# A change to a kernel

A Trainium2 kernel in raw Bass. Each change is traced through the code before it is run; then its result is given, and at the end why.

## The inputs

From the reference program:

~~~python
kernel_name = 'mk_sandwich_d1_jaxref_r8_7fdab2'
_drawn_inputs = setup_inputs
def setup_inputs(seed: int=0):
    np.random.seed(seed)
    _w = jnp.asarray
    def _L0_attn_setup():
        import jax, jax.numpy as jnp
        import numpy as np
        B, T, C, R = (8, 128, 128, 64)
        EPS = 1e-05
        key = jax.random.key(seed)
        ks = jax.random.split(key, 8)
        x = jax.random.normal(ks[0], (B, T, C), dtype=jnp.float32)
        W_attn = jax.random.normal(ks[1], (3 * C, C), dtype=jnp.float32) * 0.02
        W_proj = jax.random.normal(ks[2], (C, C), dtype=jnp.float32) * 0.02
        lora_attn_A = jax.random.normal(ks[3], (C, R), dtype=jnp.float32) * 0.02
        lora_attn_B = jax.random.normal(ks[4], (R, 3 * C), dtype=jnp.float32) * 0.02
        lora_proj_A = jax.random.normal(ks[5], (C, R), dtype=jnp.float32) * 0.02
        lora_proj_B = jax.random.normal(ks[6], (R, C), dtype=jnp.float32) * 0.02
        bn_gamma = jnp.ones((3 * C,), dtype=jnp.float32)
        bn_beta = jnp.zeros((3 * C,), dtype=jnp.float32)
        return {'x': x, 'W_attn': W_attn, 'W_proj': W_proj, 'lora_attn_A': lora_attn_A, 'lora_attn_B': lora_attn_B, 'lora_proj_A': lora_proj_A, 'lora_proj_B': lora_proj_B, 'bn_gamma': bn_gamma, 'bn_beta': bn_beta}
    _L0_attn_in = _L0_attn_setup()
    def _L0_ffn_setup():
        import jax, jax.numpy as jnp
        import numpy as np
        E = 16
        F_C = 2.0
        D = 128
        I = 4 * D
        IS = 2 * D
        B, S = (4, 128)
        key = jax.random.key(seed)
        ks = jax.random.split(key, 8)
        w = 0.02
        return {'hidden_states': jax.random.normal(ks[0], (B, S, D), dtype=jnp.float32), 'gate_w': jax.random.normal(ks[1], (E, D), dtype=jnp.float32) * w, 'Wg': jax.random.normal(ks[2], (E, I, D), dtype=jnp.float32) * w, 'Wu': jax.random.normal(ks[3], (E, I, D), dtype=jnp.float32) * w, 'Wd': jax.random.normal(ks[4], (E, D, I), dtype=jnp.float32) * w, 'Sg': jax.random.normal(ks[5], (IS, D), dtype=jnp.float32) * w, 'Su': jax.random.normal(ks[6], (IS, D), dtype=jnp.float32) * w, 'Sd': jax.random.normal(ks[7], (D, IS), dtype=jnp.float32) * w}
    _L0_ffn_in = _L0_ffn_setup()
    _d = {'L0_attn_x': _L0_attn_in['x'], 'L0_attn_W_attn': _L0_attn_in['W_attn'], 'L0_attn_W_proj': _L0_attn_in['W_proj'], 'L0_attn_lora_attn_A': _L0_attn_in['lora_attn_A'], 'L0_attn_lora_attn_B': _L0_attn_in['lora_attn_B'], 'L0_attn_lora_proj_A': _L0_attn_in['lora_proj_A'], 'L0_attn_lora_proj_B': _L0_attn_in['lora_proj_B'], 'L0_attn_bn_gamma': _L0_attn_in['bn_gamma'], 'L0_attn_bn_beta': _L0_attn_in['bn_beta'], 'L0_ffn_gate_w': _L0_ffn_in['gate_w'], 'L0_ffn_Wg': _L0_ffn_in['Wg'], 'L0_ffn_Wu': _L0_ffn_in['Wu'], 'L0_ffn_Wd': _L0_ffn_in['Wd'], 'L0_ffn_Sg': _L0_ffn_in['Sg'], 'L0_ffn_Su': _L0_ffn_in['Su'], 'L0_ffn_Sd': _L0_ffn_in['Sd']}
    _x0 = _d['L0_attn_x']
    _d['L0_attn_x'] = jax.random.normal(jax.random.fold_in(jax.random.key(seed), 1), (16, 256, 128), dtype=_x0.dtype)
    del _x0
    return _d
def setup_inputs(seed=0):
    import zlib
    import numpy as np
    out = dict(_drawn_inputs(seed))
    spreads = {'L0_attn_bn_gamma': (1.0, 0.2), 'L0_attn_bn_beta': (0.0, 0.1)}
    factors = {}
    for name, (base, spread) in spreads.items():
        noise = np.random.default_rng([zlib.crc32(name.encode()), seed]).standard_normal(out[name].shape)
        drawn = base * np.exp(spread * noise) if base else spread * noise
        out[name] = jnp.asarray(drawn.astype(out[name].dtype))
    for name, factor in factors.items():
        out[name] = (out[name] * factor).astype(out[name].dtype)
    return out
~~~

## The kernel

This version passes the check below. Parts that the changes do not touch are left out, as marked.

~~~python
from contextlib import ExitStack
import concourse.bass as bass
from concourse import mybir
F32 = mybir.dt.float32
BF16 = mybir.dt.bfloat16
F16 = mybir.dt.float16
I32 = mybir.dt.int32
ALU = mybir.AluOpType
ACT = mybir.ActivationFunctionType
AX = mybir.AxisListType.X
P = 128
EPS = 1e-5
MASKED = -1.0e30
ds = bass.ds
def pipeline(eng, body, steps, lo, hi, turn=2):
    for n in range(lo):
        body(n // turn, n % turn)
    with eng.Fori(lo // turn, hi // turn) as h:
        for k in range(turn):
            body(h, k)
    for n in range(hi, steps):
        body(n // turn, n % turn)
def stage(h, k, behind, count, turn=2):
    n = turn * h + k - behind
    if isinstance(n, int) and not 0 <= n < count:
        return None
    return n, h + (k - behind) // turn, (k - behind) % turn
def need(eng, semaphore, value):
    if not isinstance(value, int) or value > 0:
        eng.wait_ge(semaphore, value)
def build(nc, x, low_rank_in, attn_w_in, ffn_w_in, w_experts, out):
    TOK = x.shape[0]
    D = x.shape[1]
    NT = TOK // P
    B = TOK // 256
    R = low_rank_in.shape[0]
    E = w_experts.shape[0]
    CAP = TOK * 2 // E
    NS = CAP // P
    IC = w_experts.shape[2] // (3 * P)
    GU = 2 * IC * P
    SC = (ffn_w_in.shape[1] - E) // (3 * P)
    NG = TOK // 512
    NCH = TOK // P
    ROW = D + E
    DIGITS = 15
    FOUR_BIT = 21
    LEFT = (2 * DIGITS - 2 - FOUR_BIT) // 2 + 1
    UPPER = DIGITS - 8
    SIGNED = 3
    UP64 = 2.0 ** 64
    SCALE = float(D) ** -0.5
    W_UP = 64.0
    XB, OB, AHEAD = 4, 4, 4
    assert D == P and CAP == 512 and E * 8 == P and NCH * E == 512 and NG * 2 == DIGITS + 1
    table = nc.dram_tensor("token_table", [TOK, ROW], F32, kind="Internal").ap()
    SHARES = ((0, 2, 4, 6, 8, 10, 12, 14), (1, 3, 5, 7, 9, 11, 13, 15))
    NPL = len(SHARES)
    planes = [nc.dram_tensor(f"ffn_plane{m}", [TOK, D], F32, kind="Internal").ap() for m in range(NPL)]
    def plane_of(n):
        return [m for m in range(NPL) if n in SHARES[m]][0]
    def opens(n):
        return n == SHARES[plane_of(n)][0]
    def written_before(n):
        share = SHARES[plane_of(n)]
        return share[share.index(n) - 1]
    def closing(m):
        return SHARES[m][-1]
    with ExitStack() as ctx:
        def sb(name, shape, dt=F32):
            return ctx.enter_context(nc.sbuf_tensor(name, shape, dt))
        def sem(name):
            return ctx.enter_context(nc.semaphore(name))
        bank = [ctx.enter_context(nc.psum_tensor(f"bank{i}", [P, 512], F32)) for i in range(8)]
        x_sb = sb("x_sb", [P, NT, D])
        xT = sb("xT", [P, TOK])
        ident = sb("ident", [P, P])
        ident16 = sb("ident16", [P, P], BF16)
        causal = sb("causal", [P, 384], BF16)
        ones16 = sb("ones16", [P, P], F16)
        before = sb("before", [P, P], F16)
# ... lines 82 to 190 left out
        early = sb("early", [P, 4 * SC, 512])
        sgelu, sup = early[:, 0:SC, :], early[:, SC:2 * SC, :]
        shid = early[:, 2 * SC:4 * SC, :].rearrange("p (k c) n -> p k c n", k=2)
        hsum = xn[:, :, :, :].rearrange("p g i d -> p (g i d)")[:, 0:TOK].rearrange("p (t d) -> p t d", d=D)
        arrived = [xT[:, :].rearrange("p (t d) -> p t d", d=D),
                   early[:, :, :].rearrange("p c n -> p (c n)").rearrange("p (t d) -> p t d", d=D)]
# ... lines 197 to 273 left out
        sh_out_copied = sem("sh_out_copied")
        zeros_set = sem("zeros_set")
        zeroed = sem("zeroed")
        plane_loaded = [[sem(f"plane_loaded{i}_{seg}") for seg in range(4)] for i in range(2)]
        plane_added = sem("plane_added")
        place_step = sem("place_step")
        places_ready = sem("places_ready")
# ... lines 281 to 301 left out
        tail_done = sem("tail_done")
        tail_scaled = sem("tail_scaled")
        eo_scaled = sem("eo_scaled")
        scattered = [sem(f"scattered{i}") for i in range(OB)]
        sum_loaded = [sem(f"sum_loaded{i}") for i in range(4)]
        fin_step = sem("fin_step")
        fin_var = sem("fin_var")
        fin_pow = sem("fin_pow")
        fin_shift = sem("fin_shift")
        fin_normed = sem("fin_normed")
        fin_ready_pool = sem("fin_ready_pool")
        fin_ready_dve = sem("fin_ready_dve")
        stored = sem("stored")
        PER_MAX, PER_IDX = 2, 3
        PLACES = 4
        FIRST, PER = 12, 3
        SOFT = ((0, 3 * NT // 4), (3 * NT // 4, NT))
        SOFT_STEP = B + 3
        A_STEPS, A_LO, A_HI = B + 7, 8, B - 2
        def expert(n):
            return n if 0 <= n < E else None
        x_v = x.rearrange("(t q) d -> q t d", q=P)
        out_v = out.rearrange("(t q) d -> q t d", q=P)
        planes_v = [a.rearrange("(q t) d -> q t d", q=P) for a in planes]
        table_v = table.rearrange("(t q) r -> q t r", q=P)
        zeros = hid[:, 0, 0:2, :].rearrange("p c n -> p (c n)")
        LAST = ((0, 4), (4, 12), (12, 20), (20, 28), (28, 32))
        LAST_LOADS = ((0, 4), (4, 12), (12, 20), (20, 32))
        ON_DVE = (1, 5, 9, 13, 15)
        def normed(g, i, width):
            return xn[:, ds(g, 1), i, 0:width].rearrange("p a d -> p (a d)")
        block = ctx.enter_context(nc.Block())
        @block.sync
        def _(sp):
            for g in range(NG):
                if g >= 4:
                    sp.wait_ge(x_loaded[g % 4], 16 * (g // 4))
                sp.dma_start(x_sb[:, 4 * g:4 * g + 4, :], x_v[:, 4 * g:4 * g + 4, :]).then_inc(x_loaded[g % 4], 16)
            for e in range(2):
                sp.dma_start(w_gu[:, e, :], w_experts[e, :, 0:GU]).then_inc(gu_loaded[e], 16)
            for e in range(2):
                sp.dma_start(w_down[:, e, :], w_experts[e, :, GU:]).then_inc(down_loaded[e], 16)
            def load_now(n, k):
                need(sp, vals_done, n - 1)
                sp.dma_start(xT_now[:, k, :], xT[:, ds(256 * n, 256)]).then_inc(xT_now_loaded[k], 16)
            def body(h, k):
                if s := stage(h, k, -1, B):
                    load_now(s[0], s[2])
                if s := stage(h, k, 4, B):
                    n, _, kk = s
                    sp.wait_ge(xr_ready, n + 1)
                    sp.dma_start(table_v[:, ds(2 * n, 2), 0:D], xr[:, kk, :, :]).then_inc(xr_stored[kk], 16)
                if s := stage(h, k, 5, B):
                    n, _, kk = s
                    sp.wait_ge(xrT_ready, n + 1)
                    sp.dma_start(xT[:, ds(256 * n, 256)], xrT[:, kk, :]).then_inc(xrT_kept[kk], 16)
            def zero(m, lo, hi):
                rows = planes[m].rearrange("(q r) d -> q (r d)", q=P).rearrange("q (b n) -> q b n", n=1024)
                sp.dma_start(rows[:, lo:hi, :], zeros.unsqueeze(1).to_broadcast([P, hi - lo, 1024])).then_inc(zeroed, 16)
            sp.wait_ge(xT_ready, NG)
            load_now(0, 0)
            pipeline(sp, body, A_STEPS, A_LO, A_HI)
            for p in range(2):
                sp.wait_ge(soft_dve[p], 5)
            sp.dma_start(table_v[:, :, D:ROW], score[:, :, :]).then_inc(score_stored, 16)
            sp.wait_ge(score_stored, 16)
            sp.dma_start(chunked[:, :, :],
                         table.rearrange("(p j) r -> p j r", j=32)[:, :, D:ROW]).then_inc(chunks_loaded, 16)
            sp.wait_ge(zeros_set, 1)
            for m in range(NPL):
                for b in range(2):
                    zero(m, 2 * b, 2 * b + 2)
            def load_plane(m):
                n, k = closing(m), m % 2
                sp.wait_ge(scattered[n % OB], 16 * NS * (n // OB + 1))
                need(sp, plane_added, 4 * (m - 1))
                for seg in range(4):
                    t = slice(8 * seg, 8 * seg + 8)
                    sp.dma_start(arrived[k][:, t, :], planes_v[m][:, t, :]).then_inc(plane_loaded[k][seg], 16)
            for e in range(2, E + 1):
                if e < E:
                    sp.wait_ge(gu_hi_ready, e - 1)
                    sp.wait_ge(gu_lo_ready, e - 1)
                    sp.dma_start(w_gu[:, e % 2, :], w_experts[e, :, 0:GU]).then_inc(gu_loaded[e % 2], 16)
                if e > 2:
                    sp.wait_ge(eo_done, e - 2)
                    sp.dma_start(w_down[:, (e - 1) % 2, :], w_experts[e - 1, :, GU:]).then_inc(down_loaded[(e - 1) % 2], 16)
                for m in range(NPL - 1):
                    if e == closing(m) + 6:
                        load_plane(m)
            for m in range(NPL - 1):
                if closing(m) + 6 > E:
                    load_plane(m)
            sp.wait_ge(scattered[(E - 1) % OB], 16 * NS * (E // OB))
            sp.wait_ge(plane_added, 4 * (NPL - 2))
            for i, (lo, hi) in enumerate(LAST_LOADS):
                sp.dma_start(arrived[(NPL - 1) % 2][:, lo:hi, :], planes_v[NPL - 1][:, lo:hi, :]).then_inc(sum_loaded[i], 16)
            for g in range(NG):
                on_dve = sum(p < 2 * g + 2 for p in ON_DVE)
                sp.wait_ge(fin_ready_pool, 2 * g + 2 - on_dve)
                need(sp, fin_ready_dve, on_dve)
                sp.dma_start(out_v[:, 4 * g:4 * g + 4, :], x_sb[:, 4 * g:4 * g + 4, :]).then_inc(stored, 16)
            sp.wait_ge(stored, 16 * NG)
        @block.gpsimd
        def _(pool):
            done = [0]
            def step(ins):
                done[0] += 1
                ins.then_inc(consts_step, 1)
                pool.wait_ge(consts_step, done[0])
            def diagonal(tile, value, base, fill_where=ALU.not_equal):
                return nc.gpsimd.affine_select(out=tile, in_=tile, compare_op=fill_where, fill=value, base=base,
                                               pattern=[[-1, tile.shape[-1]]], channel_multiplier=1)
            step(nc.gpsimd.memset(neg_half[:], -0.5))
            step(nc.gpsimd.memset(ident[:], 0.0))
            step(diagonal(ident[:, :], 1.0, 0))
            step(nc.gpsimd.tensor_copy(ident16[:], ident[:]))
            step(nc.gpsimd.memset(causal[:], 0.0))
            for lo in (0, 256):
# ... lines 421 to 424 left out
            def first(h, k):
                if s := stage(h, k, 0, NG):
                    g = s[0]
                    pool.wait_ge(ln1_var, g + 1)
                    need(pool, ln1_done_act, 2 * (g - 1))
                    nc.gpsimd.tensor_tensor(rstd[:, k, :], veps[:, k, :], neg_half[:, 0:4],
                                            ALU.pow).then_inc(ln1_rstd, 1)
# ... lines 432 to 463 left out
            def body(h, k):
# ... lines 465 to 472 left out
                if s := stage(h, k, 4, B):
# ... lines 474 to 477 left out
                    nc.gpsimd.tensor_tensor(xr[:, kk, :, :], x_sb[:, ds(2 * n, 2), :],
                                            mv2[:, 1 - kk, :, 0:1].to_broadcast([P, 2, D]),
                                            ALU.subtract).then_inc(xr_less_mean, 1)
                    pool.wait_ge(xr_less_mean, n + 1)
                    pool.wait_ge(norm_pow, n + 2)
                    nc.gpsimd.tensor_tensor(xr[:, kk, :, :], xr[:, kk, :, :],
                                            rstd2[:, 1 - kk, 2:4].unsqueeze(2).to_broadcast([P, 2, D]),
                                            ALU.mult).then_inc(xr_ready, 1)
                if s := stage(h, k, 2, B + 2):
# ... lines 487 to 508 left out
            def gather(n):
                k = n % XB
                pool.wait_ge(idx_step, PER_IDX * (n + 1))
                if n >= XB:
                    pool.wait_ge(xg_turned, n - XB + 1)
                    pool.wait_ge(kept, n - XB + 1)
                pool.sem_inc(pool_waited, 1)
                for t in range(NS):
                    nc.gpsimd.indirect_dma_start(
                        out=xg[:, k, t, :], out_offset=None, in_=table[:, :],
                        in_offset=bass.IndirectOffsetOnAxis(ap=idx[:, n, t:t + 1], axis=0)).then_inc(gathered[k], 16)
            def scatter(n):
                k = n % OB
                if n == 0:
                    pool.wait_ge(zeroed, 32 * NPL)
                if n % PLACES == 0:
                    pool.wait_ge(places_ready, n // PLACES + 1)
# ... lines 526 to 531 left out
                for t in range(NS):
                    if n == E - 1:
                        pool.wait_ge(tail_scaled, t + 1)
                    nc.gpsimd.indirect_dma_start(
                        out=planes[plane_of(n)][:, :],
                        out_offset=bass.IndirectOffsetOnAxis(ap=place[:, n, t:t + 1], axis=0),
                        in_=eo[:, k, t, :], in_offset=None,
                        compute_op=ALU.bypass if opens(n) else ALU.add).then_inc(scattered[k], 16)
            for b in range(2):
                pool.wait_ge(xr_stored[b], 16 * (B // 2))
# ... lines 542 to 548 left out
            def last_pow(n):
                lo, hi = LAST[n]
                pool.wait_ge(fin_var, n + 1)
                nc.gpsimd.tensor_tensor(fin_rstd[:, lo:hi], fin_veps[:, lo:hi], neg_half[:, 0:hi - lo],
                                        ALU.pow).then_inc(fin_pow, 1)
            def last_adds(n):
                lo, hi = LAST[n]
                for p in range(lo // 2, hi // 2):
                    if p not in ON_DVE:
                        pool.wait_ge(fin_normed, 2 * p + 2)
                        t = slice(2 * p, 2 * p + 2)
                        nc.gpsimd.tensor_tensor(x_sb[:, t, :], x_sb[:, t, :], hsum[:, t, :],
                                                ALU.add).then_inc(fin_ready_pool, 1)
# ... lines 562 to 567 left out
        def _(pe):
            pe.wait_ge(consts_ready, 1)
            def prepare(part):
                if part == 0:
                    pe.wait_ge(attn_loaded, 16 * 2)
                    nc.tensor.matmul(bank[3][:, 0:384], ident[:, :], wa[:, :], start=True, stop=False)
                    nc.tensor.matmul(bank[3][:, 0:384], aat[:, :], ab[:, :], start=False, stop=True).then_inc(prep_pe, 1)
                    nc.tensor.matmul(bank[4][:, 0:D], ident[:, :], wp[:, :], start=True, stop=False)
                    nc.tensor.matmul(bank[4][:, 0:D], pat[:, :], pb[:, :], start=False, stop=True).then_inc(prep_pe, 1)
                elif part == 1:
                    pe.wait_ge(prep_act, 2)
# ... lines 579 to 581 left out
                    last.then_inc(prep_pe, 1)
                    nc.tensor.transpose(bank[6][:, 0:P], wmp[:, :], ident[:, :]).then_inc(prep_pe, 1)
                else:
                    pe.wait_ge(prep_act, 4)
# ... lines 586 to 630 left out
            def body(h, k):
                s0, s1, s2 = stage(h, k, 0, B), stage(h, k, 1, B), stage(h, k, 2, B)
                if s0:
# ... lines 634 to 639 left out
                    nc.tensor.matmul(sp_bank[:, P:384], zT[:, kk, P:256], xT[:, ds(256 * n, 256)],
                                     start=False, stop=True).then_inc(scores_done, 1)
                if s2:
                    n, _, kk = s2
# ... lines 644 to 649 left out
                    nc.tensor.matmul(bank[5 + kk][:, P:256], probsT[:, kk, 256:384], vals[:, kk, P:256],
                                     start=False, stop=True).then_inc(f_done, 1)
                if s1:
                    n, _, kk = s1
# ... lines 654 to 694 left out
            def turn_queries(n):
                need(pe, z_copied, n)
                need(pe, xrT_ready, n - 6)
                nc.tensor.matmul(bank[0][:, 0:256], mix[:, :], xT[:, ds(256 * n, 256)],
                                 start=True, stop=True).then_inc(z_done, 1)
# ... lines 700 to 712 left out
            def out_half(g, a):
                if a == 0:
                    pe.wait_ge(sh_hid, SC * (g + 1))
                    need(pe, sh_out_copied, g)
                for j in range(2 * a, 2 * a + 2):
                    for c in range(SC):
                        last = nc.tensor.matmul(bank[5][:, j * D:(j + 1) * D],
                                                shid[:, g % 2, c, j * P:(j + 1) * P], sd[:, c, :],
                                                start=c == 0, stop=c == SC - 1)
                if a == 1:
                    last.then_inc(sh_out_done, 1)
            def sum_counts(i):
                pe.wait_ge(counted, i + 1)
                if i >= SIGNED:
                    pe.wait_ge(counted_act, i - SIGNED + 1)
                nc.tensor.matmul(bank[6][:, 0:7], same_expert[:, :], count[:, :],
                                 start=True, stop=True).then_inc(counts_summed, 1)
            def shared(g):
                for c in range(SC):
                    if SC * g + c == DIGITS:
                        pe.wait_ge(rank_dve, 1)
                        nc.tensor.transpose(bank[0][:, 0:E], least_wide[0:E, :], ident[0:E, 0:E]).then_inc(rank_pe, 1)
                    if g < NG:
                        cols = slice(512 * g, 512 * g + 512)
# ... lines 737 to 753 left out
            pe.wait_ge(rank_dve, 11)
            base_wide = chunk_base[:, :].unsqueeze(2).to_broadcast([P, E, 32])
            for i, a in enumerate((above_sum[:, :, :], equal_taken[:, :, :], base_wide)):
                last = nc.tensor.matmul(bank[0][:, :].rearrange("p (e j) -> p e j", j=32), differ[:, :], a,
# ... lines 758 to 764 left out
            def look_up(n):
                pe.wait_ge(started_ready, n + 1)
                if n >= 1:
                    pe.wait_ge(idx_step, PER_IDX * n)
                for t in range(NS):
                    last = nc.tensor.matmul(bank[0][:, t * 33:t * 33 + 33], started[:, n % 2, t * P:(t + 1) * P],
                                            rank_steps[:, n, :], start=True, stop=True)
                last.then_inc(looked_up, 1)
            def turn_tokens(n):
                k = n % XB
                pe.wait_ge(gathered[k], 16 * NS * (n // XB + 1))
                if n >= 1:
                    pe.wait_ge(xgT_lo_ready, n)
                for t in range(NS):
                    last = nc.tensor.transpose(bank[1][:, t * P:(t + 1) * P], xg[:, k, t, 0:D], ident[:, :])
                last.then_inc(xg_turned, 1)
            def product(dst, k, c):
                cols = slice(c * P, (c + 1) * P)
                nc.tensor.matmul(dst, w_gu_hi[:, k, cols], xgT_hi[:, k, :], start=True, stop=False)
                nc.tensor.matmul(dst, w_gu_hi[:, k, cols], xgT_lo[:, k, :], start=False, stop=False)
                return nc.tensor.matmul(dst, w_gu_lo[:, k, cols], xgT_hi[:, k, :], start=False, stop=True)
            def gate_up(n, c):
                if c == 0:
                    pe.wait_ge(gu_lo_ready, n + 1)
                    pe.wait_ge(gu_hi_ready, n + 1)
                    pe.wait_ge(xgT_hi_ready, n + 1)
                    pe.wait_ge(xgT_lo_ready, n + 1)
                need(pe, gelu_done, IC * n + c - 1)
                product(bank[2 + c % 2][:, :], n % 2, c).then_inc(gate_done, 1)
                need(pe, hid_done, IC * n + c - 1)
                product(bank[4 + c % 2][:, :], n % 2, IC + c).then_inc(up_done, 1)
            def down(n):
# ... lines 797 to 801 left out
                for t in range(NS):
                    made = bank[2 + t][:, 0:D] if tail else bank[6 + k][:, t * D:(t + 1) * D]
                    for c in range(IC):
                        last = nc.tensor.matmul(made, hid[:, k, c, t * P:(t + 1) * P],
# ... lines 806 to 816 left out
                    gate_up(n, 0)
                if n >= 1:
                    down(n - 1)
                if n < E:
                    gate_up(n, 1)
                if n + 1 < E:
                    turn_tokens(n + 1)
                if n < E:
                    gate_up(n, 2)
                if n + AHEAD + 1 < E:
                    look_up(n + AHEAD + 1)
                if n < E:
                    gate_up(n, 3)
            pe.wait_ge(eo_scaled, E - 1)
            pe.wait_ge(tail_scaled, NS)
            def sum_before(b):
                if b % 2 == 0:
                    pe.wait_ge(plane_added, 4 * (NPL - 2) + b // 2 + 1)
                nc.tensor.matmul(bank[b][:, :], ident[:, :], hsum[:, 4 * b:4 * b + 4, :], start=True, stop=False)
            for b in range(4):
                sum_before(b)
            for i, (lo, hi) in enumerate(LAST_LOADS):
                pe.wait_ge(sum_loaded[i], 16)
                for b in range(lo // 4, hi // 4):
                    nc.tensor.matmul(bank[b][:, :], ident[:, :], arrived[(NPL - 1) % 2][:, 4 * b:4 * b + 4, :],
                                     start=False, stop=True).then_inc(summed, 1)
                    if b + 4 < 8:
                        sum_before(b + 4)
        @block.scalar
        def _(act):
            act.dma_start(low_rank[:, :], low_rank_in).then_inc(attn_loaded, 16)
            act.dma_start(attn_w[:, :], attn_w_in).then_inc(attn_loaded, 16)
            act.dma_start(ffn_w[:, :], ffn_w_in).then_inc(ffn_loaded, 16)
            def prepare(part):
                if part == 0:
                    act.wait_ge(prep_pe, 2)
                    nc.scalar.activation(wm_raw[:, :], bank[3][:, 0:384], ACT.Copy).then_inc(prep_act, 1)
                    nc.scalar.activation(wmp[:, :], bank[4][:, 0:D], ACT.Copy).then_inc(prep_act, 1)
                elif part == 1:
                    act.wait_ge(prep_pe, 4)
                    nc.scalar.activation(wmT[:, :].rearrange("p (r k) -> p k r", k=3),
                                         bank[5][:, 0:384].rearrange("p (k r) -> p k r", k=3),
                                         ACT.Copy).then_inc(prep_act, 1)
                    nc.scalar.activation(wmpT[:, :], bank[6][:, 0:P], ACT.Copy).then_inc(prep_act, 1)
                else:
                    act.wait_ge(prep_pe, 6)
                    nc.scalar.activation(wn[:, :, :], bank[3][:, 0:384].rearrange("p (k r) -> p k r", k=3),
# ... lines 864 to 917 left out
            def soft_exponents(p):
                act.wait_ge(soft_dve[p], 2)
                lo, hi = SOFT[p]
                nc.scalar.activation(logit[:, lo:hi, :], logit[:, lo:hi, :], ACT.Exp).then_inc(soft_exp[p], 1)
            def copy_queries(n, k):
                act.wait_ge(z_done, n + 1)
                need(act, scores_done, n - 1)
                nc.scalar.activation(zT[:, k, :], bank[0][:, 0:256], ACT.Identity,
                                     bias=mix_bias[:, 0:1]).then_inc(z_copied, 1)
# ... lines 927 to 932 left out
            def count_signs(i):
                k = i % 2
                act.wait_ge(search_step, FIRST + PER * i)
                nc.scalar.activation(below[:, :], cand[:, k, 3:4].bitcast(F32), ACT.Copy, scale=UP64).then_inc(below_ready, 1)
                act.wait_ge(below_ready, i - SIGNED + 1)
                nc.scalar.activation(signs[:, :], by_expert[:, :], ACT.Sign, bias=below[:, 0:1],
                                     scale=UP64 * (1.0 - 2.0 ** -24), accum_out=count[:, 2:3]).then_inc(counted_act, 1)
            def shared(g):
# ... lines 941 to 949 left out
                if g >= 1:
                    act.wait_ge(sh_out_done, g)
                    nc.scalar.activation(hsum[:, 4 * (g - 1):4 * g, :], bank[5][:, :].rearrange("p (j d) -> p j d", d=D),
                                         ACT.Copy).then_inc(sh_out_copied, 1)
            for g in range(NG):
                shared(g)
            def weights_hi(n):
                k = n % 2
                act.wait_ge(gu_loaded[k], 16 * (n // 2 + 1))
                need(act, up_done, IC * (n - 1))
                nc.scalar.activation(w_gu_hi[:, k, :], w_gu[:, k, :], ACT.Copy, scale=W_UP).then_inc(gu_hi_ready, 1)
            def tokens_hi(n):
                act.wait_ge(xg_turned, n + 1)
                need(act, up_done, IC * (n - 1))
                nc.scalar.activation(xgT_hi[:, n % 2, :], bank[1][:, :], ACT.Copy).then_inc(xgT_hi_ready, 1)
            def gelus(n, c):
                act.wait_ge(gate_done, IC * n + c + 1)
                need(act, hid_done, IC * n + c - 1)
                nc.scalar.activation(gelu[:, c % 2, :], bank[2 + c % 2][:, :], ACT.Gelu,
                                     scale=1.0 / W_UP).then_inc(gelu_done, 1)
# ... lines 970 to 990 left out
        def _(dve):
            nc.vector.memset(xn[:, :, :, D:D + 1], 1.0).then_inc(ln1_step, 1)
            nc.vector.memset(stat2[:, :, :, :], 1.0).then_inc(ln1_step, 1)
            nc.vector.memset(zeros, 0.0).then_inc(zeros_set, 1)
            LN1 = 8
            def stats(h, j, k):
# ... lines 997 to 1012 left out
            def shift_and_norm(g, k, i):
                if i == 0:
                    dve.wait_ge(ln1_rstd, g + 1)
                    need(dve, ln1_done_act, 2 * (g - 1))
                    nc.vector.scalar_tensor_tensor(out=shiftm[:, k, :], in0=mv[:, k, :, 0], scalar=-1.0,
                                                   in1=rstd[:, k, :], op0=ALU.mult, op1=ALU.mult).then_inc(ln1_shift, 1)
                nc.vector.tensor_scalar(normed(g, i, D), x_sb[:, ds(4 * g + i, 1), :].rearrange("p a d -> p (a d)"),
                                        mv[:, k, i, 0:1], rstd[:, k, i:i + 1], ALU.subtract,
                                        ALU.mult).then_inc(ln1_done, 1)
# ... lines 1022 to 1056 left out
            dve.wait_ge(fold_dve, 12)
            nc.vector.tensor_copy(bv_wide[:, :], bn[:, 7, 2:3].to_broadcast([P, P])).then_inc(fold_dve, 1)
            dve.wait_ge(fold_pe, 4)
            nc.vector.tensor_scalar(mix[:, :], bank[3][:, 0:D], -SCALE, None, ALU.mult).then_inc(fold_dve, 1)
# ... lines 1061 to 1110 left out
            def soft_less_max(p):
                lo, hi = SOFT[p]
                dve.wait_ge(logits_done, hi // 2)
                lg = bank[(7, 1)[p]][:, 0:(hi - lo) * E].rearrange("p (t e) -> p t e", e=E)
                nc.vector.tensor_reduce(rmax[:, lo:hi], lg, AX, ALU.max).then_inc(soft_dve[p], 1)
                dve.wait_ge(soft_dve[p], 1)
                nc.vector.tensor_tensor(logit[:, lo:hi, :], lg, rmax[:, lo:hi].unsqueeze(2).to_broadcast([P, hi - lo, E]),
                                        ALU.subtract).then_inc(soft_dve[p], 1)
            def soft_divide(p):
                lo, hi = SOFT[p]
                dve.wait_ge(soft_exp[p], 1)
                nc.vector.tensor_reduce(rsum[:, lo:hi], logit[:, lo:hi, :], AX, ALU.add).then_inc(soft_dve[p], 1)
                dve.wait_ge(soft_dve[p], 3)
                nc.vector.reciprocal(rinv[:, lo:hi], rsum[:, lo:hi]).then_inc(soft_dve[p], 1)
                dve.wait_ge(soft_dve[p], 4)
                nc.vector.tensor_tensor(score[:, lo:hi, :], logit[:, lo:hi, :],
                                        rinv[:, lo:hi].unsqueeze(2).to_broadcast([P, hi - lo, E]),
                                        ALU.mult).then_inc(soft_dve[p], 1)
# ... lines 1129 to 1185 left out
            def ranks():
                nc.vector.tensor_copy(least_wide[0:E, :],
                                      cand[0:E, 1, 0:1].bitcast(F32).to_broadcast([E, P])).then_inc(rank_dve, 1)
                dve.wait_ge(rank_pe, 1)
                nc.vector.tensor_copy(least[:, :], bank[0][:, 0:E]).then_inc(rank_dve, 1)
                dve.wait_ge(rank_dve, 2)
                dve.wait_ge(chunks_loaded, 16)
                ch = chunked[:, :, :].rearrange("p j e -> p e j")
                lw = least[:, :].unsqueeze(2).to_broadcast([P, E, 32])
                nc.vector.tensor_tensor(above[:, :, :], ch, lw, ALU.is_gt).then_inc(rank_dve, 1)
                nc.vector.tensor_tensor(equal[:, :, :], ch, lw, ALU.is_equal).then_inc(rank_dve, 1)
                def flat(a):
                    return a[:, :, :].rearrange("p e j -> p (e j)")
                for i, (src, dst) in enumerate(((above, above_sum), (equal, equal_sum))):
                    dve.wait_ge(rank_dve, 3 + i)
# ... lines 1201 to 1212 left out
                nc.vector.tensor_tensor(equal_taken[:, :, :], equal_sum[:, :, :],
                                        wanted_here[:, :].unsqueeze(2).to_broadcast([P, E, 32]),
                                        ALU.min).then_inc(rank_dve, 1)
                dve.wait_ge(rank_pe, 4)
# ... lines 1217 to 1219 left out
            def start_slots(n):
                if n >= 2:
                    dve.wait_ge(looked_up, n - 1)
                nc.vector.tensor_scalar(started[:, n % 2, :], slot_row[:, :], first_rank[:, n:n + 1], None,
                                        ALU.is_ge).then_inc(started_ready, 1)
            def index(n):
                dve.wait_ge(looked_up, n + 1)
                lk = bank[0][:, 0:NS * 33].rearrange("p (t j) -> p t j", j=33)
                nc.vector.tensor_tensor(passed[:, :, :], lk[:, :, 0:32], slot_col[:, :, :], ALU.is_le).then_inc(idx_step, 1)
                dve.wait_ge(idx_step, PER_IDX * n + 1)
                nc.vector.tensor_reduce(passed_sum[:, :], passed[:, :, :], AX, ALU.add).then_inc(idx_step, 1)
                dve.wait_ge(idx_step, PER_IDX * n + 2)
                nc.vector.scalar_tensor_tensor(out=idx[:, n, :], in0=lk[:, :, 32], scalar=32.0, in1=passed_sum[:, :],
                                               op0=ALU.mult, op1=ALU.add).then_inc(idx_step, 1)
            def places(b):
                of = slice(PLACES * b, PLACES * (b + 1))
                dve.wait_ge(idx_step, PER_IDX * PLACES * (b + 1))
                nc.vector.tensor_scalar(low_part[:, of, :], idx[:, of, :], P - 1, 5, ALU.bitwise_and,
                                        ALU.logical_shift_left).then_inc(place_step, 1)
                dve.wait_ge(place_step, b + 1)
                nc.vector.scalar_tensor_tensor(out=place[:, of, :], in0=idx[:, of, :], scalar=7, in1=low_part[:, of, :],
                                               op0=ALU.logical_shift_right, op1=ALU.bitwise_or).then_inc(places_ready, 1)
            def add_plane(m, seg):
                t = slice(8 * seg, 8 * seg + 8)
                dve.wait_ge(plane_loaded[m % 2][seg], 16 * (m // 2 + 1))
                if m >= 1:
                    dve.wait_ge(plane_added, 4 * (m - 1) + seg + 1)
                nc.vector.tensor_tensor(hsum[:, t, :], hsum[:, t, :], arrived[m % 2][:, t, :],
                                        ALU.add).then_inc(plane_added, 1)
            def keep_scores(n):
                dve.wait_ge(gathered[n % XB], 16 * NS * (n // XB + 1))
                nc.vector.tensor_scalar(weight[:, n, :].unsqueeze(2), xg[:, n % XB, :, D + n:D + n + 1], 1.0 / W_UP, None,
                                        ALU.mult).then_inc(kept, 1)
            def weights_lo(n):
                k = n % 2
                dve.wait_ge(gu_hi_ready, n + 1)
                need(dve, up_done, IC * (n - 1))
                nc.vector.scalar_tensor_tensor(out=w_gu_lo[:, k, :], in0=w_gu[:, k, :], scalar=W_UP,
                                               in1=w_gu_hi[:, k, :], op0=ALU.mult,
                                               op1=ALU.subtract).then_inc(gu_lo_ready, 1)
            def tokens_lo(n):
                k = n % 2
                dve.wait_ge(xgT_hi_ready, n + 1)
                need(dve, up_done, IC * (n - 1))
                nc.vector.tensor_tensor(xgT_lo[:, k, :], bank[1][:, :], xgT_hi[:, k, :],
                                        ALU.subtract).then_inc(xgT_lo_ready, 1)
            def scale_out(n):
# ... lines 1267 to 1270 left out
                if n == E - 1:
                    for t in range(NS):
                        dve.wait_ge(tail_done, t + 1)
                        nc.vector.tensor_scalar(eo[:, k, t, :], bank[2 + t][:, 0:D],
                                                weight[:, n, t:t + 1], None, ALU.mult).then_inc(tail_scaled, 1)
                    return
                dve.wait_ge(eo_done, n + 1)
                nc.vector.tensor_tensor(eo[:, k, :, :], bank[6 + n % 2][:, :].rearrange("p (t d) -> p t d", d=D),
                                        weight[:, n, :].unsqueeze(2).to_broadcast([P, NS, D]),
                                        ALU.mult).then_inc(eo_scaled, 1)
            def hidden(n, c):
                if c == 0:
                    need(dve, eo_done, n - 1)
                dve.wait_ge(gelu_done, IC * n + c + 1)
                dve.wait_ge(up_done, IC * n + c + 1)
                nc.vector.tensor_tensor(hid[:, n % 2, c, :], gelu[:, c % 2, :], bank[4 + c % 2][:, :],
                                        ALU.mult).then_inc(hid_done, 1)
            for n in range(2):
                start_slots(n)
            for n in range(AHEAD + 1):
                index(n)
                if n + 2 < AHEAD + 1:
                    start_slots(n + 2)
            places(0)
            weights_lo(0)
            tokens_lo(0)
            keep_scores(0)
            ADD_AFTER = 6
            ADDS = {}
            for m in range(NPL - 1):
                if closing(m) + ADD_AFTER <= E:
                    for seg in range(4):
                        ADDS.setdefault(closing(m) + ADD_AFTER + seg // 2, []).append((m, seg))
            dve.wait_ge(zeroed, 32 * NPL)
            dve.wait_ge(sh_out_copied, NG)
            for n in range(E + 1):
                later = n + AHEAD + 1
                adds = ADDS.get(n, ())
                if n < E:
                    hidden(n, 0)
                if later < E:
                    start_slots(later)
                if n + 1 < E:
                    weights_lo(n + 1)
                if n >= 1:
                    scale_out(n - 1)
                if n < E:
                    hidden(n, 1)
                if n + 1 < E:
                    tokens_lo(n + 1)
                    keep_scores(n + 1)
                if n < E:
                    hidden(n, 2)
                for m, seg in adds[:len(adds) // 2]:
                    add_plane(m, seg)
                if n < E:
                    hidden(n, 3)
                if later < E:
                    index(later)
                    if later % PLACES == PLACES - 1:
                        places(later // PLACES)
                for m, seg in adds[len(adds) // 2:]:
                    add_plane(m, seg)
            for m in range(NPL - 1):
                if closing(m) + ADD_AFTER > E:
                    for seg in range(4):
                        add_plane(m, seg)
            SMALL = 4
            def last_stats(lo, hi):
                for i in range(lo, hi):
                    if i % 4 == 0:
                        dve.wait_ge(summed, i // 4 + 1)
                    nc.vector.bn_stats(fin_stat[:, i, :], bank[i // 4][:, i % 4 * D:i % 4 * D + D]).then_inc(fin_step, 1)
            def last_var(n):
                lo, hi = LAST[n]
                made = hi + SMALL * n
                dve.wait_ge(fin_step, made)
                nc.vector.tensor_tensor(fin_sums[:, lo:hi, :], fin_stat[:, lo:hi, 1:3], fin_stat[:, lo:hi, 4:6],
                                        ALU.add).then_inc(fin_step, 1)
                nc.vector.tensor_tensor(fin_gap[:, lo:hi], fin_stat[:, lo:hi, 1], fin_stat[:, lo:hi, 4],
# ... lines 1351 to 1360 left out
            def last_shift(n):
                lo, hi = LAST[n]
                dve.wait_ge(fin_pow, n + 1)
                nc.vector.scalar_tensor_tensor(out=fin_less[:, lo:hi], in0=fin_sums[:, lo:hi, 0], scalar=-0.5,
                                               in1=fin_rstd[:, lo:hi], op0=ALU.mult, op1=ALU.mult).then_inc(fin_shift, 1)
            def last_add(n):
                lo, hi = LAST[n]
                for p in ON_DVE:
                    if lo <= 2 * p < hi:
                        dve.wait_ge(fin_normed, 2 * p + 2)
                        t = slice(2 * p, 2 * p + 2)
                        nc.vector.tensor_tensor(x_sb[:, t, :], x_sb[:, t, :], hsum[:, t, :],
                                                ALU.add).then_inc(fin_ready_dve, 1)
            last_stats(*LAST[0])
# ... lines 1375 to 1386 left out
def kernel(**inputs):
# ... lines 1388 to 1405 left out
    arrays = {k: np.ascontiguousarray(v) for k, v in arrays.items()}
    nc = bacc.Bacc("TRN2", target_bir_lowering=False, num_devices=1)
    args = {k: nc.dram_tensor(f"in_{k}", v.shape, mybir.dt.from_np(v.dtype), kind="ExternalInput").ap()
            for k, v in arrays.items()}
    out = nc.dram_tensor("out", (x.shape[0] * x.shape[1], d), F32, kind="ExternalOutput").ap()
    build(nc, *args.values(), out)
    r = run_bass_kernel_spmd(nc, [{f"in_{k}": v for k, v in arrays.items()}], core_ids=[0])
    return r.results[0]["out"].reshape(x.shape)
~~~

## The check

Each version is built for the chip and then run in the instruction-level simulator with its race detector on. The run must end, and the outputs must be finite and agree with the reference within bounds. A version can fail by a data race, a semaphore race, a deadlock, NaN or inf, wrong values, a read of memory that it has not written, or a refusal by the build. The simulator fills memory that was never written with NaN and refuses most reads of bytes that still belong to an earlier tile.

## Change 1, to the kernel above

~~~diff
--- before.py
+++ after.py
@@ -54,7 +54,7 @@
     XB, OB, AHEAD = 4, 4, 4
     assert D == P and CAP == 512 and E * 8 == P and NCH * E == 512 and NG * 2 == DIGITS + 1
     table = nc.dram_tensor("token_table", [TOK, ROW], F32, kind="Internal").ap()
-    SHARES = ((0, 2, 4, 6, 8, 10, 12, 14), (1, 3, 5, 7, 9, 11, 13, 15))
+    SHARES = ((0, 1), (2, 3), (4, 5), (6, 7), (8, 9), (10,), (11,), (12,), (13,), (14,), (15,))
     NPL = len(SHARES)
     planes = [nc.dram_tensor(f"ffn_plane{m}", [TOK, D], F32, kind="Internal").ap() for m in range(NPL)]
     def plane_of(n):
@@ -314,6 +314,10 @@
         stored = sem("stored")
         PER_MAX, PER_IDX = 2, 3
         PLACES = 4
+        EARLY_ZEROS = 2
+        ON_VECTOR = NPL - 2
+        def added_at(m):
+            return closing(m) + (5 if closing(m) < 11 else 4)
         FIRST, PER = 12, 3
         SOFT = ((0, 3 * NT // 4), (3 * NT // 4, NT))
         SOFT_STEP = B + 3
@@ -341,6 +345,13 @@
                 sp.dma_start(w_gu[:, e, :], w_experts[e, :, 0:GU]).then_inc(gu_loaded[e], 16)
             for e in range(2):
                 sp.dma_start(w_down[:, e, :], w_experts[e, :, GU:]).then_inc(down_loaded[e], 16)
+            def zero(m, lo, hi):
+                rows = planes[m].rearrange("(q r) d -> q (r d)", q=P).rearrange("q (b n) -> q b n", n=1024)
+                sp.dma_start(rows[:, lo:hi, :], zeros.unsqueeze(1).to_broadcast([P, hi - lo, 1024])).then_inc(zeroed, 16)
+            sp.wait_ge(zeros_set, 1)
+            for m in range(EARLY_ZEROS):
+                for b in range(2):
+                    zero(m, 2 * b, 2 * b + 2)
             def load_now(n, k):
                 need(sp, vals_done, n - 1)
                 sp.dma_start(xT_now[:, k, :], xT[:, ds(256 * n, 256)]).then_inc(xT_now_loaded[k], 16)
@@ -355,9 +366,6 @@
                     n, _, kk = s
                     sp.wait_ge(xrT_ready, n + 1)
                     sp.dma_start(xT[:, ds(256 * n, 256)], xrT[:, kk, :]).then_inc(xrT_kept[kk], 16)
-            def zero(m, lo, hi):
-                rows = planes[m].rearrange("(q r) d -> q (r d)", q=P).rearrange("q (b n) -> q b n", n=1024)
-                sp.dma_start(rows[:, lo:hi, :], zeros.unsqueeze(1).to_broadcast([P, hi - lo, 1024])).then_inc(zeroed, 16)
             sp.wait_ge(xT_ready, NG)
             load_now(0, 0)
             pipeline(sp, body, A_STEPS, A_LO, A_HI)
@@ -367,8 +375,7 @@
             sp.wait_ge(score_stored, 16)
             sp.dma_start(chunked[:, :, :],
                          table.rearrange("(p j) r -> p j r", j=32)[:, :, D:ROW]).then_inc(chunks_loaded, 16)
-            sp.wait_ge(zeros_set, 1)
-            for m in range(NPL):
+            for m in range(EARLY_ZEROS, NPL):
                 for b in range(2):
                     zero(m, 2 * b, 2 * b + 2)
             def load_plane(m):
@@ -387,10 +394,10 @@
                     sp.wait_ge(eo_done, e - 2)
                     sp.dma_start(w_down[:, (e - 1) % 2, :], w_experts[e - 1, :, GU:]).then_inc(down_loaded[(e - 1) % 2], 16)
                 for m in range(NPL - 1):
-                    if e == closing(m) + 6:
+                    if e == added_at(m):
                         load_plane(m)
             for m in range(NPL - 1):
-                if closing(m) + 6 > E:
+                if added_at(m) > E:
                     load_plane(m)
             sp.wait_ge(scattered[(E - 1) % OB], 16 * NS * (E // OB))
             sp.wait_ge(plane_added, 4 * (NPL - 2))
@@ -829,19 +836,20 @@
                     gate_up(n, 3)
             pe.wait_ge(eo_scaled, E - 1)
             pe.wait_ge(tail_scaled, NS)
-            def sum_before(b):
+            for b in range(8):
                 if b % 2 == 0:
-                    pe.wait_ge(plane_added, 4 * (NPL - 2) + b // 2 + 1)
-                nc.tensor.matmul(bank[b][:, :], ident[:, :], hsum[:, 4 * b:4 * b + 4, :], start=True, stop=False)
-            for b in range(4):
-                sum_before(b)
+                    pe.wait_ge(plane_loaded[ON_VECTOR % 2][b // 2], 16 * (ON_VECTOR // 2 + 1))
+                nc.tensor.matmul(bank[b][:, :], ident[:, :], arrived[ON_VECTOR % 2][:, 4 * b:4 * b + 4, :],
+                                 start=True, stop=False)
+            for b in range(8):
+                if b % 2 == 0:
+                    pe.wait_ge(plane_added, 4 * (ON_VECTOR - 1) + b // 2 + 1)
+                nc.tensor.matmul(bank[b][:, :], ident[:, :], hsum[:, 4 * b:4 * b + 4, :], start=False, stop=False)
             for i, (lo, hi) in enumerate(LAST_LOADS):
                 pe.wait_ge(sum_loaded[i], 16)
                 for b in range(lo // 4, hi // 4):
                     nc.tensor.matmul(bank[b][:, :], ident[:, :], arrived[(NPL - 1) % 2][:, 4 * b:4 * b + 4, :],
                                      start=False, stop=True).then_inc(summed, 1)
-                    if b + 4 < 8:
-                        sum_before(b + 4)
         @block.scalar
         def _(act):
             act.dma_start(low_rank[:, :], low_rank_in).then_inc(attn_loaded, 16)
@@ -1295,12 +1303,11 @@
             weights_lo(0)
             tokens_lo(0)
             keep_scores(0)
-            ADD_AFTER = 6
             ADDS = {}
-            for m in range(NPL - 1):
-                if closing(m) + ADD_AFTER <= E:
+            for m in range(ON_VECTOR):
+                if added_at(m) < E:
                     for seg in range(4):
-                        ADDS.setdefault(closing(m) + ADD_AFTER + seg // 2, []).append((m, seg))
+                        ADDS.setdefault(added_at(m) + seg // 2, []).append((m, seg))
             dve.wait_ge(zeroed, 32 * NPL)
             dve.wait_ge(sh_out_copied, NG)
             for n in range(E + 1):
@@ -1331,8 +1338,8 @@
                         places(later // PLACES)
                 for m, seg in adds[len(adds) // 2:]:
                     add_plane(m, seg)
-            for m in range(NPL - 1):
-                if closing(m) + ADD_AFTER > E:
+            for m in range(ON_VECTOR):
+                if added_at(m) >= E:
                     for seg in range(4):
                         add_plane(m, seg)
             SMALL = 4
~~~

### Trace

1. Hunks in order.
- `SHARES` becomes eleven groups, so `NPL` = 11. This touches the DRAM `planes`, `opens`, `written_before` and `closing`.
- New names `EARLY_ZEROS = 2`, `ON_VECTOR = NPL - 2` = 9 and `added_at(m)`.
- On sync, `zero` moves ahead of the token work. Planes 0 and 1 are zeroed early after `zeros_set`, and planes 2 to 10 at the old place.
- On sync, `load_plane(m)` is keyed by `added_at(m)`. It touches `arrived`, `plane_loaded` and `plane_added`.
- On the PE, the final sum reads plane 9 from `arrived[1]`, then `hsum`, then plane 10, into banks 0 to 7.
- On DVE, `ADDS` covers m in 0..8, keyed by `added_at(m) + seg // 2`. The leftover adds use `added_at(m) >= E`.

2. Values. `closing` is 1, 3, 5, 7, 9, 10, 11, 12, 13, 14, 15 for m = 0..10. `added_at` is 6, 8, 10, 12, 14, 15, 15, 16, 17, 18, 19. Planes 5 and 6 share 15, because closing 10 adds 5 and closing 11 adds 4.

3. Zeroing. Can the early zeroing read unset bytes, or hang? The third DVE instruction, `nc.vector.memset(zeros, 0.0).then_inc(zeros_set, 1)`, has no wait before it, so sync passes `sp.wait_ge(zeros_set, 1)`. Each plane takes two DMAs of [128, 2, 1024] from the 1024-wide `zeros`, which is 4096 elements per partition and matches 32 rows of 128. The total is 22 DMAs, or 352 increments, and both `pool.wait_ge(zeroed, 32 * NPL)` and `dve.wait_ge(zeroed, 32 * NPL)` ask for 352. The DVE wait stands before `hidden(0, 0)` overwrites `hid`. Closed.

4. Scatters. Experts 10 to 15 each open a plane and write it with bypass over zeros. For expert 3, `written_before` gives 2. The lines that wait on it are left out of `scatter`. `load_plane(0)` waits for `scattered[1]` at 64, `load_plane(5)` for `scattered[2]` at 192 and `load_plane(9)` for `scattered[2]` at 256, all of which match `n // OB + 1`. Closed as far as printed.

5. The load guard. `need(sp, plane_added, 4 * (m - 1))` protects `arrived[m % 2]`, which plane m-2 used. It counts adds, so it is right only if the first 4(m-1) increments are exactly planes 0 to m-2. Does DVE issue the adds in plane order?
- Planes 0 to 3 use keys 6,7 / 8,9 / 10,11 / 12,13. In order, increments 1 to 16.
- Plane 4: key 14 holds (4,0),(4,1), increments 17 and 18.
- Key 15 is filled by m = 4, then 5, then 6: (4,2),(4,3),(5,0),(5,1),(6,0),(6,1). These are increments 19 to 24.
- Key 16: (5,2),(5,3),(6,2),(6,3), increments 25 to 28.
- Planes 7 and 8 follow the loop, increments 29 to 36.
So the order breaks: (6,0) and (6,1) come before (5,2) and (5,3).

6. Does the broken order hang? In iteration 15, (6,0) waits for `plane_loaded[0][0]` at 64. Sync issues `load_plane(6)` at e = 15 after `scattered[3]` at 192 and `plane_added` at 20, and (4,3) brings the count to 20. Expert 11 is scattered well before. No cycle there.

7. Is `load_plane(6)` safe? It overwrites `arrived[0]`, which holds plane 4. The 20 increments include (4,0) to (4,3). Safe.

8. `load_plane(7)` is issued at e = 16, after `eo_done` at 14, `scattered[0]` at 256 (expert 12) and `plane_added` at 4 * 6 = 24. It overwrites all four segments of `arrived[1]`, which holds plane 5. Increment 24 is (6,1), at the end of DVE iteration 15. At that moment (5,2) and (5,3) have not been issued, as they are the first adds of iteration 16, behind `scale_out(15)`, which waits for `tail_done`. Nothing makes sync wait for 25 or 26. The DMA into `arrived[1][:, 16:32, :]` is therefore unordered with the DVE reads in `add_plane(5, 2)` and `add_plane(5, 3)`. The only wait of (5,2) on the load side is `plane_loaded[1][2]` at 48, which plane 5 itself satisfies.

9. Could another wait order them? `eo_done` comes from the PE and `scattered[0]` from expert 12, and neither depends on the iteration 16 adds. Expert 12's scatter can be done before DVE finishes iteration 15. The race stays open. If the DMA lands first, hsum also gets plane 7 twice and plane 5 not at all in those segments.

10. The semaphore. Sync knows through (5,0) and (5,1) that segments 0 and 1 of plane 5 landed. Plane 5's segment 2 DMA takes `plane_loaded[1][2]` to 48 and plane 7's DMA takes it to 64, and no wait orders plane 7's DMA after the wait at 48. The Trainium skill (DMA page) warns that two DMAs in flight on one semaphore can satisfy a wait early, and that DMAs on one queue are unordered in completion. Both DMAs also write the same bytes.

11. The add-to-add guard. (6,2) waits for `plane_added` at 4 * 5 + 3 = 23, but the write of `hsum` segment 2 by (5,2) is increment 25, so 23 is already met. (6,3) waits for 24 while (5,3) is 26. These reads of `hsum` have no semaphore behind the preceding DVE write. The Trainium skill (Vector engine page) states that a same-engine read-after-write is not made safe by the DRAIN. In iteration 16 nothing else stands between these adds, so this is a second unordered access, independent of the DMA.

12. Remaining adds. (6,0) waits for 21, which is (5,0), and (6,1) for 22, which is (5,1). (5,2) waits for 19, which is (4,2). (7,0) waits for 25, past (6,0) at 23. (7,1) waits for 26, past (6,1) at 24. (7,2) waits for 27, which is (6,2), and (7,3) for 28. Plane 8 is in order. These close.

13. Final sum. Plane 9 is loaded after `plane_added` 32, so (7,3) has read `arrived[1]`. The PE waits for `plane_loaded[1][seg]` at 80, five loads. Plane 10 is loaded into `arrived[0]` after 36, past plane 8. The PE waits for 33 to 36 for `hsum`. Each bank has one start=True matmul, then two accumulating ones, and `LAST_LOADS` covers banks 0 to 7. The waits on `eo_scaled` at 15 and `tail_scaled` at 4 precede them. Closed.

14. Ranking. The counting guard at 24 lets plane 7 overwrite plane 5's unread half on every schedule, and the `hsum` adds (6,2) and (6,3) are unguarded. A semaphore complaint on `plane_loaded[1][2]` is the nearest rival, and wrong values would follow if nothing were reported. The likely first report is an unordered access to `arrived[1]`, or to `hsum`, so the forecast is a data race.

Verdict before the run: it fails with a data race (chance of passing: 4 in 100).

### Result

The version failed with a data race.

~~~text
RaceCondition: Single-core race (core 0)
READ(early) without proper synchronization with prior op WRITE(early) that updates plane_loaded1_2 to 64, but this READ only waited on plane_loaded1_2 >= 48. The prior op is SDMA packets on HWDGE queue of SP (qSPDynamicHW) engines 0,1,2,3,4,5,6,7,8,9,10,11,12,13,14,15 (#142 on engine 0).
Prior Instruction I-338 :  SP DMACopy out=[dt.float32@early_set+2048:[[4096, 128], [1, 1024]]] in=[dt.float32@ffn_plane7_set+2048:[[4096, 128], [1, 1024]]] queue=qSPDynamicHW mode=Copy oob_is_err=True cce_op=AluOpType.bypass single_packet=False ant_dge_precooked=True  update:S[plane_loaded1_2]+=16
Current Instruction I-5515 : DVE TensorTensor wait:S[plane_added]>=19 out=[dt.float32@xn_set+2048:[[4128, 128], [1, 1024]]] in=[dt.float32@xn_set+2048:[[4128, 128], [1, 1024]], dt.float32@early_set+2048:[[4096, 128], [1, 1024]]] op=AluOpType.add  update:S[plane_added]++1
~~~

## Trying a fix

Step 8 found this. The READ is add_plane(5, 2), waiting for plane_added 19 and plane_loaded1_2 48; the WRITE to 64 is plane 7's load. Plane 6's shared key 15 miscounts load_plane(7)'s guard of 24. Restoring plane order at added_at also closes step 11.

~~~diff
--- before.py
+++ after.py
@@ -318,5 +318,5 @@
         ON_VECTOR = NPL - 2
         def added_at(m):
-            return closing(m) + (5 if closing(m) < 11 else 4)
+            return closing(m) + (5 if closing(m) < 12 else 4)
         FIRST, PER = 12, 3
         SOFT = ((0, 3 * NT // 4), (3 * NT // 4, NT))
~~~

Plane 6 moves to 16, hence into the final DVE loop. Keys 15 and 16 then hold only planes 4 and 5, so increments 21 to 24 belong to plane 5 and 25 to 28 to plane 6. Both counting guards become exact. Sync issues loads 6 and 7 after the last weight load, so waiting there should close no cycle. The left-out scatter waits, now for adjacent experts, are the main remaining risk. Chance of passing: 88 in 100.

The patched version passed the check.

The run confirms the one-line patch in the simulator, not on a chip, and with it the zeroing, scatters and final sum, though none was tested alone. It cures the fault: increments now follow plane order. It gives up starting plane 6 at 15, with its load and first two adds; its adds now follow the expert loop. Planes 6 and 7 now share the value 16, but harmlessly: both are added in the loop after the experts, which finishes one plane before the next. Making `ADDS` issue segments in plane order is another place to mend. The forecast's "left-out scatter waits" named a risk in unseen lines.

## Why change 1 failed

A guard that counts `plane_added` names a plane only while the adds are issued in plane order. `load_plane` relies on that in `need(sp, plane_added, 4 * (m - 1))`, and the change broke it where `added_at` gave planes 5 and 6 one start. In the passing kernel `NPL` is 2, so one plane is added and no buffer is reused.

A chip is exposed too. Nothing in the code orders the plane 7 DMA of segments 2 and 3 against (5,2) and (5,3), and (5,2) stands behind `scale_out(15)`, so plane 7 can replace plane 5 in the sum. Not run.

The trace in hindsight. The forecast was right. Steps 5 and 8 decided it, and both hold.

Step 11 is false in "nothing else stands between these adds": (5,3) stands between (5,2) and (6,2), and (6,2) between (5,3) and (6,3). The Trainium skill (Vector engine page) measured that one intervening op removes the stale read. The missing semaphore order in step 11 is real, since 23 and 24 precede 25 and 26. No run shows how the checker treats it. The patched version has that order back, as (6,2) waits for 23, and (5,2) is then increment 23.

Step 4 rested partly on left-out lines of `scatter`. The pass of the patched version, which has the same scatters, zeroing and final sum, bears out steps 3, 4 and 13 for the simulator.

To carry over. When a guard counts a shared semaphore as "everything up to item m is done", and a change alters when items are scheduled, list the actual issue order of the increments and check which item brings the count to each threshold. This holds most of all where two items come to share a slot.
